# A change to a kernel

A Trainium2 kernel in raw Bass. Each change is traced through the code before it is run; then its result is given, and at the end why.

## The inputs

The reference program's inputs, by name, type and shape:

~~~text
x: float32 [2, 256, 256]
ctx_1024: float32 [2, 4096, 256]
mask_BxS2_bk0: bool [2, 4096]
mask_BxS2_ik0: int32 [2, 4096]
L0_xattn_Wq: float32 [256, 256]
L0_xattn_bq: float32 [256]
L0_xattn_Wk: float32 [256, 256]
L0_xattn_bk: float32 [256]
L0_xattn_Wv: float32 [256, 256]
L0_xattn_bv: float32 [256]
L0_xattn_Wo: float32 [256, 256]
L0_xattn_bo: float32 [256]
L0_attn_scale1: float32 [256]
L0_attn_scale2: float32 [256]
L0_attn_gamma: float32 [256]
L0_attn_qkv_w: float32 [768, 256]
L0_attn_proj_w: float32 [256, 256]
L0_attn_proj_b: float32 [256]
L0_attn_conv1_w: float32 [512, 256]
L0_attn_conv1_b: float32 [512]
L0_attn_conv2_w: float32 [256, 512]
L0_attn_conv2_b: float32 [256]
L0_ffn_w1_w: float32 [1024, 256]
L0_ffn_w1_s: float32 [1024]
L0_ffn_w2_w: float32 [1024, 256]
L0_ffn_w2_s: float32 [1024]
L0_ffn_h1_w: float32 [1024, 1024]
L0_ffn_h1_s: float32 [1024]
L0_ffn_h2_w: float32 [1024, 1024]
L0_ffn_h2_s: float32 [1024]
L0_ffn_w3_w: float32 [256, 1024]
L0_ffn_w3_s: float32 [256]
L1_xattn_Wq: float32 [256, 256]
L1_xattn_bq: float32 [256]
L1_xattn_Wk: float32 [256, 256]
L1_xattn_bk: float32 [256]
L1_xattn_Wv: float32 [256, 256]
L1_xattn_bv: float32 [256]
L1_attn_Wq: float32 [256, 256]
L1_attn_Wk: float32 [256, 256]
L1_attn_Wv: float32 [256, 256]
L1_attn_gamma: float32 [1]
L1_ffn_gate_w: float32 [8, 256]
L1_ffn_w_gate: float32 [8, 128, 256]
L1_ffn_w_up: float32 [8, 128, 256]
L1_ffn_w_down: float32 [8, 256, 128]
L2_xattn_Wq: float32 [256, 256]
L2_xattn_bq: float32 [256]
L2_xattn_Wk: float32 [256, 256]
L2_xattn_bk: float32 [256]
L2_xattn_Wv: float32 [256, 256]
L2_xattn_bv: float32 [256]
L2_attn_W_k: float32 [256, 256]
L2_attn_W_v: float32 [256, 256]
L2_attn_W_o: float32 [256, 256]
L2_ffn_router_w: float32 [256, 8]
L2_ffn_router_b: float32 [8]
L2_ffn_routed_w1: float32 [8, 256, 128]
L2_ffn_routed_w3: float32 [8, 256, 128]
L2_ffn_routed_w2: float32 [8, 128, 256]
L2_ffn_shared_w1: float32 [2, 256, 128]
L2_ffn_shared_w3: float32 [2, 256, 128]
L2_ffn_shared_w2: float32 [2, 128, 256]
L3_xattn_q_w: float32 [256, 256]
L3_xattn_q_b: float32 [256]
L3_xattn_k_w: float32 [256, 256]
L3_xattn_k_b: float32 [256]
L3_xattn_v_w: float32 [256, 256]
L3_xattn_v_b: float32 [256]
L3_attn_Wq: float32 [256, 256]
L3_attn_Wk: float32 [256, 256]
L3_attn_Wv: float32 [512, 256]
L3_attn_Wg: float32 [512, 256]
L3_attn_Wo: float32 [256, 512]
L3_attn_gnorm_w: float32 [128]
L3_ffn_wq: float32 [256, 256]
L3_ffn_bq: float32 [256]
L3_ffn_wk: float32 [256, 256]
L3_ffn_bk: float32 [256]
L3_ffn_wv: float32 [256, 256]
L3_ffn_bv: float32 [256]
L3_ffn_wo: float32 [256, 256]
L3_ffn_bo: float32 [256]
L3_ffn_ln1_g: float32 [256]
L3_ffn_ln1_b: float32 [256]
L3_ffn_ln2_g: float32 [256]
L3_ffn_ln2_b: float32 [256]
L3_ffn_wr: float32 [256, 8]
L3_ffn_w1: float32 [8, 256, 1024]
L3_ffn_b1: float32 [8, 1024]
L3_ffn_w2: float32 [8, 1024, 256]
L3_ffn_b2: float32 [8, 256]
~~~

## The kernel

This version passes the check below. Parts that the changes do not touch are left out, as marked.

~~~python
import itertools
from contextlib import ExitStack
import numpy as np
import concourse.bass as bass
from concourse import mybir
ALU = mybir.AluOpType
ACT = mybir.ActivationFunctionType
F32 = mybir.dt.float32
BF16 = mybir.dt.bfloat16
U8 = mybir.dt.uint8
I32 = mybir.dt.int32
F32R = mybir.dt.float32r
AX = mybir.AxisListType.X
T = 512
KEYS = 4096
# ... lines 16 to 50 left out
    def then_inc(self, *a):
        return self
# ... lines 53 to 57 left out
class Program:
# ... lines 59 to 61 left out
    def inc(self, what, *point, by=1):
        what = f"{self.name}_{what}"
        self.count[what] = self.count.get(what, 0) + by
        assert self.at.get(point, (what,))[0] == what, point
        self.latest = self.at[point] = (what, self.count[what])
        return self.semaphore(what), by
# ... lines 68 to 71 left out
    def lands(self, what, *point):
        return self.inc(what, *point, by=16)
    def end(self, stage):
        self.at["end", self.name, stage] = self.latest
    def wait_ge(self, *points):
        need = {}
        for p in points:
            if p is None:
                continue
            what, value = self.at.get(p, (None, 0))
            assert what or type(self.e) is Silent, p
            if value > max(self.seen.get(what, 0), need.get(what, 0)):
                need[what] = value
        for what, value in need.items():
            self.seen[what] = value
            self.e.wait_ge(self.semaphore(what), value)
    def wait_last(self):
        what, value = self.latest
# ... lines 90 to 110 left out
        before = [p for b in slot for p in self.banks.busy.get(b, ())]
# ... lines 112 to 126 left out
def perceiver(nc, pack, x_in, ctx_n, ctx_t, mask0, mask1, rows9, out):
    with ExitStack() as ctx:
# ... lines 129 to 131 left out
        def both(name, shape):
# ... lines 133 to 135 left out
        CT, CTr = both("CT", [128, 2, 8192])
        CN, CNr = both("CN", [128, 64, 256])
        X = sb("X", [128, 4, 256])
        H, Hr = both("H", [128, 4, 256])
        HT, HTr = both("HT", [128, 2, 512])
        CST = sb("CST", [128, SPAN["c"][1]])
        SM = sb("SM", [128, 1200])
        AR, ARr = both("AR", [128, 15640])
        CNf = CN[:].rearrange("p a b -> p (a b)")
        CNrf = CNr[:].rearrange("p a b -> p (a b)")
        CTf = CT[:].rearrange("p a b -> p (a b)")
# ... lines 147 to 154 left out
        def view(base, off, *shape):
            n = int(np.prod(shape))
            a = base[:, off:off + n]
            if len(shape) == 2:
                a = a.rearrange("p (a b) -> p a b", b=shape[1])
            if len(shape) == 3:
                a = a.rearrange("p (a b c) -> p a b c", b=shape[1], c=shape[2])
            if len(shape) == 4:
                a = a.rearrange("p (a b c d) -> p a b c d", b=shape[1], c=shape[2], d=shape[3])
            return a
# ... lines 165 to 214 left out
        def norm_dve(dv, s, src, dst, mv, rs, *points, name="h", scale=1.0, eps=1e-5):
# ... lines 216 to 220 left out
            for i in range(4):
                dv.wait_ge((name + "_rs", s))
                ve.tensor_scalar(dst[:, i, :], src[:, i, :], mv[:, i, 0:1], rs[:, i:i + 1], ALU.subtract,
# ... lines 224 to 239 left out
                ac.e.activation(junk[:, i, :], src[:, i, :], ACT.Square, accum_out=ss[:, i:i + 1]).then_inc(
                    *ac.inc("square", name + "_ss", s, i))
            ac.wait_ge((name + "_inv", s))
            ac.e.activation(rs, rs, ACT.Sqrt).then_inc(*ac.inc("root", name + "_rs", s))
        def rms_dve(dv, s, name, src, dst, ss, rs):
            ve = dv.e
            dv.wait_ge(*[(name + "_ss", s, i) for i in range(4)])
            ve.tensor_scalar(rs, ss, 1.0, 0.0, ALU.mult, ALU.add).then_inc(*dv.inc("norm", name + "_var", s))
            dv.wait_ge((name + "_var", s))
            ve.reciprocal(rs, rs).then_inc(*dv.inc("norm", name + "_inv", s))
            for i in range(4):
                dv.wait_ge((name + "_rs", s))
                ve.tensor_scalar(dst[:, i, :], src[:, i, :], rs[:, i:i + 1], None, ALU.mult).then_inc(
                    *dv.inc("norm", name, s, i))
        def turn_pe(pe, s, name, src, rows, gone):
            for i in range(4):
                b, before = PB.take((name, s, i), *gone(i))
                pe.wait_ge(*before, (rows, s, i), ("cst",))
                pe.e.transpose(PS[:, b, 0:128], src[:, i, 0:128], ident)
                pe.e.transpose(PS[:, b, 128:256], src[:, i, 128:256], ident).then_inc(
                    *pe.inc("turned", name + "_ps", s, i))
        def turn_out(pr, s, name, dst, which):
            for i in range(which, 4, 2):
                pr.wait_ge((name + "_ps", s, i))
                copy = pr.e.copy if which else pr.e.tensor_copy
                copy(dst[:, :, tok(i)], bank(name, s, i)[:, 0:256].rearrange("p (k t) -> p k t", k=2)).then_inc(
                    *pr.inc("turn", name, s, i))
        def turn_all(pe, s, name, src, rows):
            turn_pe(pe, s, name, src, rows, lambda i: [(name, s, i)])
        def add_row_pool(pl, s, row, *points):
            for i in range(4):
                pl.wait_ge(*points)
                pl.e.tensor_tensor(X[:, i, :], X[:, i, :], row, ALU.add).then_inc(*pl.inc("row", "row", s, i))
        def add_x_dve(dv, s, i, use, *points):
            dv.wait_ge(*points)
            dv.e.tensor_tensor(X[:, i, :], bank(*use)[:, 0:256], X[:, i, :], ALU.add).then_inc(*dv.inc("x", "x", s, i))
            x_done(dv, s, i, ("x", s, i))
        W9, w9_load = placed("s9", CNf, 9216)
# ... lines 278 to 283 stand in the diff
        Wq9, Wk9, Wv9 = mat(W9["Wq"], 2), mat(W9["Wk"], 2), mat(W9["Wv"], 2)
        kd9 = nc.dram_tensor("k_tiles", (2, 2, 128, 4, KEYS), F32, kind="Internal").ap()
        vd9 = nc.dram_tensor("v_ones", (128, 2, 16, 576), F32, kind="Internal").ap()
        md9 = nc.dram_tensor("mask_row", (2, KEYS), F32, kind="Internal").ap()
        KEY_JOBS = [(b, m, c) for b in range(2) for m in range(2) for c in range(8)]
        JOBS = {}
        upto = {"k": 0, "v": 0}
        for place, kinds in (("b1", "kvkv"), ("t1", "k"), ("s1a", "vv"), ("s1b", "vv"), ("s1c", "v"), ("h1", "v"),
                             ("t1b", "k"), ("b2", "kv"), ("t2", "k"), ("s2", "v"), ("b3", "kk"), ("t3", "k"),
                             ("h3", "v"), ("b4", "kv"), ("t4", "k"), ("b5", "kvk"), ("t5", "v"), ("h5", "v"),
                             ("b6", "kkkk"), ("t6", "k"), ("h6", "v"), ("b7", "kvk"), ("t7", "v"),
                             ("s7", "v"), ("b8", "kvkv"), ("t8", "k"), ("r8", "v"), ("b9", "vvk"),
                             ("t9", "k"), ("s9", "kvkvvv"), ("heads", "kvkvkvkvk")):
            JOBS[place] = []
            for kind in kinds:
                JOBS[place].append((kind, upto[kind]))
                upto[kind] += 1
        assert upto == {"k": 32, "v": 32}, upto
        START_V = [n for kind, n in JOBS["s9"] if kind == "v"]
        V_SLOT = [START_V.index(n) % 4 if n in START_V else n % 2 for n in range(32)]
        V_BEFORE = [max([m for m in range(n) if V_SLOT[m] == V_SLOT[n]], default=None) for n in range(32)]
        def job_halves(kind, n):
            if kind == "k":
                b2, m, c = KEY_JOBS[n]
                s0 = b2 * KEYS + c * 512
                return [(slice(0, 512), [(Wk9[:, kt, tok(m)], CT[:, kt, s0:s0 + 512])], kt == 0, kt == 1)
                        for kt in range(2)]
            return [(slice(y * 256, y * 256 + 256), [(CT[:, kt, (2 * n + y) * 128:(2 * n + y) * 128 + 128], Wv9[:, kt, :])
                                                     for kt in range(2)], True, True) for y in range(2)]
        def job_half_pe(pe, ring, kind, n, half):
            cols, pairs, first, final = job_halves(kind, n)[half]
            if half == 0:
                b, before = ring.take(("job", kind, n), ("job", kind, n))
                pe.wait_ge(*before, ("w", 9))
            z = mm(pe.e, bank("job", kind, n)[:, cols], pairs, first, final)
            if half:
                z.then_inc(*pe.inc("keys", "job_ps", kind, n))
        def job_pe(pe, ring, kind, n):
            for half in range(2):
                job_half_pe(pe, ring, kind, n, half)
        def jobs_pe(pe, place):
            for kind, n in JOBS.get(place, ()):
                job_pe(pe, PB, kind, n)
        def job_act(ac, kind, n):
            ps = bank("job", kind, n)
            if kind == "k":
                m = KEY_JOBS[n][1]
                ac.wait_ge(("job_ps", kind, n), ("stored", kind, n - 4) if n > 3 else None)
                ac.e.activation(KR9[n % 4], ps, ACT.Identity, bias=W9["bk"][:, m:m + 1]).then_inc(
                    *ac.inc("keys", "job", kind, n))
            else:
                slot, gone = V_SLOT[n], V_BEFORE[n]
                v = VS9[slot].rearrange("p (y c) -> p y c", y=2)[:, :, 0:272].rearrange("p y (h r) -> p y h r", r=17)
                ac.wait_ge(("job_ps", kind, n), ("v_ones", slot) if gone is None else ("stored", kind, gone))
                ac.e.copy(v[:, :, :, 0:16], ps.rearrange("p (y h r) -> p y h r", y=2, r=16)).then_inc(
                    *ac.inc("keys", "job", kind, n))
        def half_pe(pe, place, y):
            n = JOBS[place][0][1]
            b, before = PB.take(("half", n, y), ("job", "v", n) if y else ("half", n))
            pe.wait_ge(*before, ("w", 9))
            mm(pe.e, PS[:, b, 0:256], [(CT[:, kt, (2 * n + y) * 128:(2 * n + y) * 128 + 128], Wv9[:, kt, :])
                                       for kt in range(2)]).then_inc(
                *(pe.inc("keys", "job_ps", "v", n) if y else pe.inc("keys", "half_ps", n)))
        def half_act(ac, place, y):
            n = JOBS[place][0][1]
            v = VS9[V_SLOT[n]].rearrange("p (y c) -> p y c", y=2)[:, y, 0:272].rearrange("p (h r) -> p h r", r=17)
            ac.wait_ge(("job_ps", "v", n) if y else ("half_ps", n), ("stored", "v", V_BEFORE[n]))
            ac.e.copy(v[:, :, 0:16], bank("half", n, y)[:, 0:256].rearrange("p (h r) -> p h r", r=16)).then_inc(
                *(ac.inc("keys", "job", "v", n) if y else ac.inc("keys", "half", n)))
        def jobs_act(ac, jobs):
            for kind, n in jobs:
                job_act(ac, kind, n)
        def job_pool(pl, kind, n):
            if kind == "v":
                return
            ge, r, head = pl.e, KR9[n % 4], KH9[n % 2]
            pl.wait_ge(("job", kind, n), ("stored", kind, n - 2) if n > 1 else None)
# ... lines 361 to 367 stand in the diff
                pl.e.memset(v[:, :, 0:272].rearrange("p y (h r) -> p y h r", r=17)[:, :, :, 16], 1.0).then_inc(
                    *pl.inc("fill", "v_ones_h", k))
                pl.wait_last()
                pl.e.memset(v[:, :, 272:288], 1.0).then_inc(*pl.inc("fill", "v_ones", k))
                pl.wait_last()
        def jobs_pool(pl, place, *points):
            for kind, n in JOBS[place]:
                if kind == "k":
                    pl.wait_ge(*points)
                job_pool(pl, kind, n)
        def job_sp(sp, kind, n):
            if kind == "k":
                b2, m, c = KEY_JOBS[n]
                sp.wait_ge(("k_rest", 9, n))
# ... lines 382 to 388 stand in the diff
                    *sp.lands(f"v_out{V_SLOT[n]}", "stored", kind, n))
        def jobs_sp(sp, *places, kinds="vk"):
            for k in kinds:
                for place in places:
                    for kind, n in JOBS[place]:
                        if kind == k:
                            job_sp(sp, kind, n)
        def begin_pe(pe, s):
            jobs_pe(pe, f"b{s}")
            after(pe, s)
        def begin_act(ac, s, rs, name="h"):
            jobs_act(ac, JOBS[f"b{s}"][:1])
            after(ac, s)
            norm_act(ac, s, rs, name)
            jobs_act(ac, JOBS[f"b{s}"][1:])
        OB = H
        W0, w0_load = placed("s0", AR, 13312)
        M_AT = 11367
        MB = view(CNf, M_AT, 2048).bitcast(BF16)
        MW = [view(CNf, M_AT + 2048 + 1024 * k, 1024).bitcast(I32) for k in range(2)]
        MU = [w.bitcast(U8) for w in MW]
        SC, TR, MR = banks.ring((0, 1), (2, 3)), banks.ring((4,), (5,)), banks.ring((6,), (7,))
        OR = banks.ring((0,), (1,), (2,), (3,))
        def tile_of(g):
            return 2 * (g // 8) + g % 2
        def part_of(g):
            return g % 8 // 2
        def chunk_of(g, h):
            return 8 * (g // 8) + 2 * part_of(g) + h
        def last_use(k):
            return 8 * (k // 8) + 2 * (k % 8 // 2) + 1, k % 2
        def xattn(s, W, scale, places, masked):
            sm_begin()
            rs_n, st, mv = sm(4), sm(4, 6), sm(4, 2)
            Wq, Wk, Wv = (mat(W[k], 2) for k in ("Wq", "Wk", "Wv"))
            w_at, ct_at, pt_at, p_at, cn_at = places
            CTH, CTR = ([view(ARr, ct_at + 2048 * k + o, 2, 512) for k in range(3)] for o in (0, 1024))
# ... lines 426 to 429 left out
            CNH = [view(a, o, 4, 256) for a, o in ((CNrf, 8192), (ARr, cn_at), (ARr, cn_at + 1024))]
# ... lines 431 to 552 left out
            def rest_of_context(pr, k, *pieces):
                pr.wait_ge(("cth", s, k))
                for kt, c in pieces or [(slice(0, 2), slice(0, 512))]:
                    z = pr.e.tensor_tensor(CTR[k % 3][:, kt, c], context_t(k)[:, kt, c], CTHf[k % 3][:, kt, c],
                                           ALU.subtract)
                z.then_inc(*pr.inc("rest", "ctr", s, k))
            def dve_part(dv):
# ... lines 560 to 579 left out
                for m in range(2):
                    dv.wait_ge(("qnh", s, m))
                    ve.tensor_tensor(QNR[:, m, :], bank("q2", s, m), QNHf[:, m, :], ALU.subtract).then_inc(
# ... lines 583 to 634 left out
                def rest_of_weights(g, h):
                    u = 2 * g + h
                    dv.wait_ge(("pth", s, g, h))
                    ve.tensor_tensor(PTR[u % 3], bank("pt", s, g, h), PTHf[u % 3], ALU.subtract).then_inc(
# ... lines 639 to 681 left out
            def act_part(ac):
                ae = ac.e
                def split_t(k):
                    ac.wait_ge(("ct", k // 2), ("s_ps", s, *last_use(k - 3)) if k > 2 else None)
                    ae.copy(CTH[k % 3], context_t(k)).then_inc(*ac.inc("head", "cth", s, k))
                def split_n(k):
                    ac.wait_ge(("cn", s, k // 8, k % 8 // 2), ("mix", s, *last_use(k - 3)) if k > 2 else None)
                    ae.copy(CNH[k % 3], context_n(k, CN)).then_inc(*ac.inc("head", "cnh", s, k))
# ... lines 690 to 760 left out
            def pool_part(pl):
                def split_n(k):
                    pl.wait_ge(("cnh", s, k))
                    for y in range(4):
                        z = pl.e.tensor_tensor(context_n(k, CNr)[:, y, :], context_n(k, CN)[:, y, :], CNHf[k % 3][:, y, :],
                                               ALU.subtract)
# ... lines 767 to 789 left out
        def load_context(sp, s, b):
            for q in range(4):
                if s or b:
                    sp.wait_ge(("mix", s, 2 * q + 1, 1) if b else ("hp_ps", 1, 7) if s == 3 else ("mix", s - 3, 9 + 2 * q, 1))
                sp.e.dma_start(CN[:, q * 8:q * 8 + 8, :], ctx_n[:, b * 32 + q * 8:b * 32 + q * 8 + 8, :]).then_inc(
                    *sp.lands(f"cn{q}", "cn", s, b, q))
        def sync_0(sp):
            se = sp.e
            se.dma_start(*cst_load).then_inc(*sp.lands("cst", "cst"))
            se.dma_start(X[:], x_in.rearrange("b (i p) d -> p (b i) d", p=128)).then_inc(*sp.lands("x_in", "x_in"))
            se.dma_start(*w0_load).then_inc(*sp.lands("w0", "w", 0))
            for b in range(2):
                se.dma_start(MW[b], mask0[b:b + 1, :].partition_broadcast(128)).then_inc(*sp.lands(f"mu{b}", "mu", b))
                for q in range(4 * b, 4 * b + 4):
                    se.dma_start(CT[:, :, q * 1024:q * 1024 + 1024], ctx_t[:, :, q * 1024:q * 1024 + 1024]).then_inc(
                        *sp.lands(f"ct{q}", "ct", q))
                if b == 0:
                    load_context(sp, 0, 0)
            se.dma_start(*w9_load).then_inc(*sp.lands("w9", "w", 9))
            se.dma_start(MI9.rearrange("p (b t) -> p b t", b=2), mask1.rearrange("b (p t) -> p b t", p=128)).then_inc(
                *sp.lands("mask1", "mask1"))
            load_context(sp, 0, 1)
            sp.wait_ge(("s_ps", 0, 15, 1))
            se.dma_start(*qkv_load).then_inc(*sp.lands("w1", "w", 1))
            se.dma_start(*s1_load).then_inc(*sp.lands("w1b", "wb", 1))
            for q in range(2):
                at = SPAN["s2"][0] + 2048 * q
                sp.wait_ge(("mix", 0, 9 + 2 * q, 1))
                se.dma_start(CNf[:, 2048 * q:2048 * q + 2048], pack[:, at:at + 2048]).then_inc(*sp.lands(f"w12_{q}", "w12", q))
        def sync_1(sp):
            sp.wait_ge(("mask_row",))
            sp.e.dma_start(md9.rearrange("b (p t) -> p b t", p=128), MB9.bitcast(F32).rearrange("p (b t) -> p b t", b=2)).then_inc(
                *sp.lands("mask_out", "mask_out"))
# ... lines 823 to 841 left out
        def pe_1(pe):
# ... lines 843 to 857 left out
            for b2, m in bm:
                b, before = PB.take(("km", 1, b2, m), ("km", 1, b2, m), ("ksum", 1, b2, m))
# ... lines 860 to 864 left out
            for b2, m in bm:
                q = QF1[:, m, b2 * 256:b2 * 256 + 256]
                b, before = PB.take(("at", 1, b2, m), ("at", 1, b2, m))
                pe.wait_ge(*before, ("km", 1, b2, m), ("ks", 1, b2, m), ("q", 1, 0), ("q", 1, 1))
# ... lines 869 to 895 left out
        def dve_1(dv):
# ... lines 897 to 910 left out
            for b2, m in bm:
                ps = bank("km", 1, b2, m)
                c = ksum[:, 2 * b2 + m:2 * b2 + m + 1]
                dv.wait_ge(("km_ps", 1, b2, m))
                ve.tensor_tensor(KM1[:, b2, m, :], ps[:, 0:128], W1["bd16"], ALU.mult).then_inc(
                    *dv.inc("mixed", "km", 1, b2, m))
# ... lines 917 to 976 left out
        def pool_1(pl):
            ge = pl.e
            weights_pool_1(pl)
            pl.wait_ge(*w1)
            ge.tensor_tensor(W1["pb"], W1["pb"], W1["gamma"], ALU.mult).then_inc(*pl.inc("row", "pbg", 1))
            ge.tensor_tensor(W1["c2b"], W1["c2b"], W1["gamma"], ALU.mult).then_inc(*pl.inc("row", "c2g", 1))
            for i in range(4):
                pl.wait_ge(("h", 1, i), ("pbg", 1))
                ge.tensor_tensor(HB1[:, i, :], H[:, i, :], W1["pb"], ALU.add).then_inc(*pl.inc("row", "hb", 1, i))
            jobs_pool(pl, "b1", *[("zt", 1, i, 1) for i in range(4)])
            jobs_pool(pl, "t1")
            for i in range(4):
                pl.wait_ge(("yh", 1, i), *[("z2", 1, j) for j in range(4)])
                ge.tensor_tensor(Y1[:, i, :], Y1[:, i, :], X[:, i, :], ALU.add).then_inc(*pl.inc("row", "xy", 1, i))
            for i in range(4):
                pl.wait_ge(("xy", 1, i), ("c2g", 1))
                ge.tensor_tensor(Y1[:, i, :], Y1[:, i, :], W1["c2b"], ALU.add).then_inc(*pl.inc("row", "xyb", 1, i))
# ... lines 994 to 1001 left out
        W12R = [view(CNrf, 2048 * k, 2, 1024) for k in range(2)]
        W12H = [view(CNrf, 4096 + 2048 * k, 2, 1024) for k in range(2)]
        HF2 = [view(a, 0, 8, 512) for a in (AR, CNf, AR)]
        HR2 = [view(a, 0, 8, 512) for a in (ARr, CNrf, ARr)]
        HH2 = [view(a, 4096, 8, 512) for a in (ARr, CNrf, ARr)]
# ... lines 1007 to 1009 left out
        HTH2, HTR2 = view(CNrf, 8192, 2, 512), HTr
        W3F = [Hf, HT[:].rearrange("p a b -> p (a b)")]
        W3R = [Hrf, HTr[:].rearrange("p a b -> p (a b)")]
        W3H = [CNrf[:, 8192:9216], ARr[:, 14336:15360]]
# ... lines 1014 to 1019 left out
        def turn_rest_dve(dv, s, head, dst):
            for i in range(4):
                dv.wait_ge(("hth", s, i))
                dv.e.tensor_tensor(dst[:, :, tok(i)], bank("ht", s, i)[:, 0:256].rearrange("p (k t) -> p k t", k=2),
                                   head[:, :, tok(i)].bitcast(F32), ALU.subtract).then_inc(*dv.inc("turn", "ht", s, i))
# ... lines 1025 to 1060 left out
        def dve_2(dv):
# ... lines 1062 to 1065 left out
            def rest_of_hidden(l, m):
                dv.wait_ge(("hh", l, m))
                ve.tensor_tensor(HR2[l][:, m, :], HF2[l][:, m, :], HH2[l][:, m, :].bitcast(F32), ALU.subtract).then_inc(
                    *dv.inc("rest", "hr", l, m))
            def rest_of_layer(n):
                dv.wait_ge(("hwh", n))
                ve.tensor_tensor(HWR[n % 3], HWF[n % 3], HWH[n % 3].bitcast(F32), ALU.subtract).then_inc(
# ... lines 1073 to 1095 left out
        def act_2(ac):
# ... lines 1097 to 1101 left out
            def head_of_layer(n):
                ac.wait_ge(("hw", n), ("hp_ps", (n - 3) // 8, (n - 3) % 8) if n > 2 else None)
                ae.copy(HWH[n % 3], HWF[n % 3]).then_inc(*ac.inc("head", "hwh", n))
# ... lines 1105 to 1128 left out
        def weights_pool_1(pl):
            pl.wait_ge(("mix", 0, 15, 1))
            for k in range(8):
                raw, c = CNf[:, 512 * k:512 * k + 512], slice(512 * k, 512 * k + 512)
                head = CNrf[:, 4096 + 512 * k:4608 + 512 * k]
                pl.wait_ge(("w12", k // 4))
                pl.e.tensor_copy(head, raw).then_inc(*pl.inc("split", "w12h", k))
                pl.wait_ge(("w12h", k))
                pl.e.tensor_tensor(CNrf[:, c], raw, head.bitcast(F32), ALU.subtract).then_inc(
                    *pl.inc("split", "w12r", k))
        def weights_pool_2(pl):
            for j in range(2):
                for k in range(2):
                    c = slice(512 * k, 512 * k + 512)
                    pl.wait_ge(("w3", 2, j), ("u_ps", 2, 7))
                    pl.e.tensor_copy(W3H[j][:, c], W3F[j][:, c]).then_inc(*pl.inc("split", "w3h", j, k))
                    pl.wait_ge(("w3h", j, k))
                    z = pl.e.tensor_tensor(W3R[j][:, c], W3F[j][:, c], W3H[j][:, c].bitcast(F32), ALU.subtract)
                    z.then_inc(*(pl.inc("split", "w3r", j) if k else pl.inc("split", "w3r_half", j)))
# ... lines 1148 to 1153 left out
        def sync_2(sp):
# ... lines 1155 to 1157 left out
            se.dma_start(SC2, pack[:, s0 + 6144:s0 + SPAN["s2"][1]]).then_inc(*sp.lands("w2s", "w2s", 2))
            def layer(n):
# ... lines 1160 to 1162 left out
                se.dma_start(HWF[n % 3], pack[:, at:at + 1024]).then_inc(*sp.lands(f"hw{n % 3}", "hw", n))
# ... lines 1164 to 1166 left out
            se.dma_start(W3F[0], pack[:, s0 + 4096:s0 + 5120]).then_inc(*sp.lands("w23_0", "w3", 2, 0))
            jobs_sp(sp, "b2", "t2")
            sp.wait_ge(("u_ps", 2, 7))
            se.dma_start(W3F[1], pack[:, s0 + 5120:s0 + 6144]).then_inc(*sp.lands("w23_1", "w3", 2, 1))
# ... lines 1171 to 1175 left out
            se.dma_start(*w3_load).then_inc(*sp.lands("w3", "w", 3))
# ... lines 1177 to 1179 left out
        def sync_3(sp):
# ... lines 1181 to 1184 left out
            sp.e.dma_start(*w4_load).then_inc(*sp.lands("w4", "w", 4))
# ... lines 1186 to 1278 left out
        def sync_4(sp):
            after(sp, 4)
            sp.e.dma_start(*w5_load).then_inc(*sp.lands("w5", "w", 5))
# ... lines 1282 to 1329 left out
        def experts(s, W, WR, n, n_gated, R, RT, work, gate_first, HTH, HTR, GUH, DH):
# ... lines 1331 to 1397 left out
            def rows_rest_dve(dv):
                dv.wait_ge(("hth", s))
                for kt in range(2):
                    z = dv.e.tensor_tensor(HTR[kt], HT[:, kt, :], HTH[:, kt, :].bitcast(F32), ALU.subtract)
                z.then_inc(*dv.inc("rest", "htr", s))
            def dve_part(dv):
# ... lines 1404 to 1408 left out
                for e in range(n):
# ... lines 1410 to 1427 left out
                    if e < n - 1:
                        dv.wait_ge(("hh", s, e))
                        ve.tensor_tensor(HBR[e % 3], h, HBH[e % 2].bitcast(F32), ALU.subtract).then_inc(
# ... lines 1431 to 1437 left out
            def rows_head_act(ac):
                ac.wait_ge(*ht_all(s))
                ac.e.copy(HTH, HT[:]).then_inc(*ac.inc("head", "hth", s))
            def head_gate_up(ac, e):
                if e < n:
                    ac.wait_ge(late(e), ("u_ps", s, e - 2) if e > 2 else None)
                    ac.e.copy(GUH[e % 2][:, 0:256], W[f"g{e}"])
                    ac.e.copy(GUH[e % 2][:, 256:512], W[f"u{e}"]).then_inc(*ac.inc("head", "guh", s, e))
            def head_down(ac, e):
                if e < n - 1:
                    ac.wait_ge(late(e), ("down", s, e - 3) if e > 2 else None)
                    ac.e.copy(DH[e % 3], W[f"d{e}"]).then_inc(*ac.inc("head", "dh", s, e))
            def act_part(ac):
# ... lines 1451 to 1456 left out
                for e in range(n):
# ... lines 1458 to 1470 left out
                    if e < n - 1:
                        ac.wait_ge(ready(e), ("down", s, e - 2) if e > 1 else None)
                        ae.copy(HBH[e % 2], HB[e % 3]).then_inc(*ac.inc("head", "hh", s, e))
                if gate_first:
                    half_act(ac, f"h{s}", 1)
            def rest_gate_up(dv, e):
                if e < n:
                    dv.wait_ge(("guh", s, e))
                    for k, kind in enumerate("gu"):
                        z = dv.e.tensor_tensor(WR[f"{kind}{e}"], W[f"{kind}{e}"],
                                               GUH[e % 2][:, 256 * k:256 * k + 256].bitcast(F32), ALU.subtract)
                    z.then_inc(*dv.inc("rest", "gur", s, e))
            def rest_down(dv, e):
                if e < n - 1:
                    dv.wait_ge(("dh", s, e))
                    dv.e.tensor_tensor(WR[f"d{e}"], W[f"d{e}"], DH[e % 3].bitcast(F32), ALU.subtract).then_inc(
# ... lines 1487 to 1496 left out
        pe_experts_5, dve_experts_5, act_experts_5, rows_rest_5, rows_head_5 = experts(
            5, W5, WR5, 8, 8, R5, RT5, 2322, True, view(CNrf, 8192, 2, 512),
# ... lines 1499 to 1509 left out
        def dve_5(dv):
# ... lines 1511 to 1528 left out
            ve.tensor_tensor(rest5, rw5, parts5[:, :, 0], ALU.subtract).then_inc(*dv.inc("route", "rw_rest", 5))
            ve.tensor_tensor(parts5[:, :, 1], rw5, parts5[:, :, 0], ALU.subtract).then_inc(*dv.inc("route", "rw_p1", 5))
# ... lines 1531 to 1533 left out
            ve.tensor_tensor(parts5[:, :, 2], rest5, parts5[:, :, 1], ALU.subtract).then_inc(
# ... lines 1535 to 1556 left out
        def sync_5(sp):
            after(sp, 5)
            sp.e.dma_start(*w6_load).then_inc(*sp.lands("w6", "w", 6))
# ... lines 1560 to 1563 left out
        def sync_6(sp):
# ... lines 1565 to 1568 left out
            sp.e.dma_start(*w7_load).then_inc(*sp.lands("w7", "w", 7))
# ... lines 1570 to 1589 left out
        def attention(s, QP, KP, VP, CTX, PT, RC, dsel, scale, ready, out, extra=(None, None), free=None,
# ... lines 1591 to 1593 left out
            def pe_score(pe, u):
# ... lines 1595 to 1603 left out
                z.then_inc(*pe.inc("attend", "st_ps", s, u))
# ... lines 1605 to 1641 left out
            def act_part(ac):
                for what, u in attention_steps():
                    b2, g, cols = of_unit(u)
                    if what == "score":
                        for y in range(2):
                            b = banks.of("st", s, u, y)[0]
                            ac.wait_ge(("st_ps", s, u), ("mix", s, u - R) if u >= R else None)
# ... lines 1649 to 1773 left out
        def sync_7(sp):
            se = sp.e
            after(sp, 7)
            se.dma_start(*w8_load).then_inc(*sp.lands("w8", "w", 8))
# ... lines 1778 to 1802 left out
        def dve_8(dv):
# ... lines 1804 to 1816 left out
            ve.tensor_tensor(ex8, top8b, top8, ALU.subtract).then_inc(*dv.inc("route", "under", 8))
# ... lines 1818 to 1834 left out
            ve.tensor_tensor(rest8, w8, parts8[:, :, 0, :], ALU.subtract).then_inc(*dv.inc("route", "w_rest", 8))
            ve.tensor_tensor(parts8[:, :, 1, :], w8, parts8[:, :, 0, :], ALU.subtract).then_inc(
                *dv.inc("route", "w_p1", 8))
            dv.wait_ge(("w_rest", 8), ("w_p1", 8))
            ve.tensor_tensor(parts8[:, :, 2, :], rest8, parts8[:, :, 1, :], ALU.subtract).then_inc(
                *dv.inc("route", "w_p2", 8))
            dv.wait_ge(("w_p2", 8), ("oh2", 8))
            for n, oh in enumerate((oh8, oh8b)):
                ve.tensor_tensor(R8[:, :, 24 * n:24 * n + 24].rearrange("p a (k e) -> p a k e", k=3),
                                 oh.unsqueeze(2).to_broadcast([128, 4, 3, 8]),
                                 parts8[:, n].rearrange("p k a -> p a k").unsqueeze(3).to_broadcast([128, 4, 3, 8]),
                                 ALU.mult).then_inc(*dv.inc("route", "R", 8))
            dve_experts_8(dv)
            dv.end(8)
        def act_8(ac):
            begin_act(ac, 8, s8_rs)
            warm(ac, ACT.Exp)
            turn_out(ac, 8, "ht", HT, 1)
            rows_head_8(ac)
            jobs_act(ac, JOBS["t8"])
            ac.wait_ge(("under", 8))
            ac.e.activation(ex8, ex8, ACT.Exp).then_inc(*ac.inc("route", "ex", 8))
            warm(ac, ACT.Silu)
            jobs_act(ac, JOBS["r8"])
            act_experts_8(ac)
            end_act(ac, 8)
        VP9 = view(CNf, 0, 32, 288)
        def pool_8(pl):
            jobs_pool(pl, "b8", ("R", 8))
            jobs_pool(pl, "t8")
            pl.end(8)
        def sync_8(sp):
            after(sp, 8)
            sp.e.dma_start(*w8_late).then_inc(*sp.lands("w8b", "late", 8))
            jobs_sp(sp, "b8", "t8", "r8")
            fixed_rows(sp, 0)
            for i in range(2):
                fetch(sp, i, ("job_ps", "k", 15), ("job_ps", "v", 15))
            for q in range(4):
                sp.wait_ge(*[("stored", "v", n) for n in range(16)])
                sp.e.dma_start(CNf[:, 2304 * q:2304 * q + 2304], vd9[:, 0, 4 * q:4 * q + 4, :]).then_inc(
                    *sp.lands(f"v_in{q}", "v_in", 0, q))
        sm_begin()
        s9_rs = sm(4)
        MX9, ri9 = sm(2, 2, 2, 4), sm(2, 2, 2)
# ... lines 1880 to 1886 stand in the diff
        RT9 = [view(AR, o + 512 * k, 512) for k in range(2)]
        CX9 = [view(AR, o + 1024 + 256 * k, 256) for k in range(2)]
        o += 1536
        MM9 = view(AR, o, 2, 2, 128)
        PT9 = [view(a, 0, 4, 256) for a in (Hf, HT[:].rearrange("p a b -> p (a b)"), AR[:, 12288:13312],
                                            AR[:, o + 512:o + 1536], CTf[:, 10240:11264], CTf[:, 11264:12288])]
        SEL9 = mat(W9["select"], 2)
        AHEAD = 10
        def of_pair(p):
            return p // 8, p % 8, slice((p // 8) * 256, (p // 8) * 256 + 256)
        jobs, PAIR_JOBS = list(JOBS["heads"]), {}
        for p in range(5):
            PAIR_JOBS[8 * p + 1] = jobs.pop(0)
            if jobs:
                PAIR_JOBS[8 * p + 5] = jobs.pop(0)
        assert not jobs
        def start_steps():
            jobs = list(JOBS["s9"])
            for u in range(2 * AHEAD):
                if u == 0:
                    yield "select", 0, 0
                    yield ("job", *jobs.pop(0))
                yield "best", u // 2, u % 2
                if u == 8:
                    yield "select", 1, 0
                if u % 2 and jobs:
                    yield ("job", *jobs.pop(0))
                if u == 15:
                    yield "best_rows", 0, 0
                if u == 17:
                    yield "turn_rows", 0, 0
            assert not jobs
        def pair_steps():
            for g in range(128):
                p, k = g // 8, g % 8
                if g + AHEAD < 128:
                    yield "beside", g, 0
# ... lines 1924 to 1927 left out
                    yield "beside", g, 1
                    if g:
                        yield "mix", 2 * g - 1, 0
                else:
                    yield "both", g, 0
                    yield "both", g, 1
# ... lines 1934 to 1949 left out
        def pe_9(pe):
            te = pe.e
            begin_pe(pe, 9)
            def best_bank(g, e):
                b, before = BP9.take(("best", 9, g, e), ("best", 9, g, e))
                pe.wait_ge(*before, ("km", g // 2), ("qm", g // 8 % 8))
                return b
            def best(g, e, b, y):
                b2, pr, _ = of_pair(g // 8)
                c = 2 * (g % 8 // 2) + y
                return te.matmul(PS[:, b + y, :], QQ9[ROWS9[e], pr, tok(2 * b2 + g % 2)],
                                 KB9[g // 8 % 3][ROWS9[e], c * 512:c * 512 + 512], start=True, stop=True,
# ... lines 1962 to 1966 left out
            def score(p, s, e, b, z):
                _, pr, cols = of_pair(p)
                c = 2 * s + z
                return te.matmul(PS[:, b, z * 256:z * 256 + 256], KB9[p % 3][ROWS9[e], c * 128:c * 128 + 128],
                                 QQ9[ROWS9[e], pr, cols], start=True, stop=True, skip_group_check=True)
            def best_beside(g, e, p, s):
                b = best_bank(g, e)
                for y in range(2):
# ... lines 1975 to 1977 left out
                    score(p, s + y, 1 - e, bs, 1).then_inc(*pe.inc("score", "st_ps", 9, p, s + y, 1 - e))
                last.then_inc(*pe.inc("best", "best_ps", 9, g, e))
            def both(p, s):
# ... lines 1981 to 1986 left out
                a.then_inc(*pe.inc("score", "st_ps", 9, p, s, 0))
                b.then_inc(*pe.inc("score", "st_ps", 9, p, s, 1))
# ... lines 1989 to 1993 left out
            def select(n):
# ... lines 1995 to 2001 left out
                z.then_inc(*pe.inc("proj", "sel_ps", n))
# ... lines 2003 to 2024 left out
            for what, n, k in pair_steps():
                if what == "beside":
                    best_beside(n + AHEAD, k, n // 8, 2 * (n % 8))
                if what == "both":
                    both(n // 8, 2 * (n % 8) + k)
# ... lines 2030 to 2050 left out
        def dve_9(dv):
# ... lines 2052 to 2062 left out
            def best_rows(p):
                a = p % 2
                to = MM9[:, a].rearrange("p i (e c) -> p e i c", e=2)
                dv.wait_ge(("best", 9, 8 * p + 7, 0), ("best", 9, 8 * p + 7, 1), ("mm", 9),
                           ("row_ps", 9, p - 2) if p > 1 else None)
                ve.tensor_reduce(to[:, :, :, 32], MX9[:, a], AX, ALU.max).then_inc(*dv.inc("best", "mxs", 9, p))
# ... lines 2069 to 2075 left out
            for m in range(2):
                dv.wait_ge(("q_ps", 9, m))
                ve.tensor_scalar(RT9[m], bank("q", 9, m), W9["bq"][:, m:m + 1], 0.25, ALU.add, ALU.mult).then_inc(
                    *dv.inc("split", "q_scaled", m))
                dv.wait_ge(("q_head", m))
                ve.tensor_tensor(QP9[:, 1, m, :], RT9[m], QP9[:, 0, m, :].bitcast(F32), ALU.subtract).then_inc(
                    *dv.inc("split", "q_rest", m))
            for what, n, k in itertools.chain(start_steps(), pair_steps()):
                if what == "best":
                    best(n, k)
                if what == "beside":
# ... lines 2087 to 2105 left out
        def act_9(ac):
# ... lines 2107 to 2111 left out
            for m in range(2):
                ac.wait_ge(("q_scaled", m), ("job_ps", "k", 15), ("job_ps", "v", 15))
                ae.copy(QP9[:, 0, m, :], RT9[m]).then_inc(*ac.inc("split", "q_head", m))
            def exp(p, s, e):
                i = 16 * p + s
                ac.wait_ge(("st_ps", 9, p, s, e), ("mix", 9, (i - 6) // 16, (i - 6) % 16) if i > 5 else None)
                if i == 3:
                    ac.wait_ge(*[("stored", "v", max(m for m in START_V if V_SLOT[m] == slot)) for slot in (2, 3)])
                ae.activation(PT9[i % 6][:, 2 * e:2 * e + 2, :],
                              bank("st", 9, p, s, e).rearrange("p (c q) -> p c q", c=2), ACT.Exp).then_inc(
                    *ac.inc("exp", "e", 9, p, s, e))
            def exp_both(p, s):
                i, b = 16 * p + s, banks.of("st", 9, p, s, 2)[0]
                ac.wait_ge(("st_ps", 9, p, s, 0), ("st_ps", 9, p, s, 1), ("mix", 9, (i - 6) // 16, (i - 6) % 16))
                ae.activation(PT9[i % 6], PS[:, b:b + 2, :].rearrange("p e (c q) -> p (e c) q", c=2), ACT.Exp).then_inc(
                    *ac.marks("exp", [("e", 9, p, s, e) for e in range(2)]))
            for what, n, k in start_steps():
                if what == "job":
                    job_act(ac, n, k)
                if what == "select":
                    for pr in range(4 * n, 4 * n + 4):
                        ac.wait_ge(("sel_ps", n))
                        ae.activation(QQ9[:, pr, :], bank("sel", pr), ACT.Identity, bias=W9["ones2"]).then_inc(*ac.inc("proj", "qm", pr))
            for what, n, k in pair_steps():
                if what == "beside":
                    exp(n // 8, 2 * (n % 8), 1 - k)
                    exp(n // 8, 2 * (n % 8) + 1, 1 - k)
                if what == "both":
                    exp_both(n // 8, 2 * (n % 8) + k)
                if what == "job":
                    job_act(ac, n, k)
                if what == "mix" and n % 16 == 15:
                    p = n // 16
                    ac.wait_ge(("mix", 9, p, 15), ("fin_ps", 9, p - 2) if p > 1 else None)
                    ae.copy(CX9[p % 2], PS[:, 7, 0:256]).then_inc(*ac.inc("mixed", "cx", 9, p))
            end_act(ac, 9)
        def pool_9(pl):
            after(pl, 9)
            values_ones(pl, (2, 3))
# ... lines 2151 to 2165 stand in the diff
                    b2, pr, _ = of_pair(n)
                    x = X[:, 2 * b2:2 * b2 + 2, 32 * pr:32 * pr + 32]
                    pl.wait_ge(("fin_out", 9, n), ("fin", 9, n - 1) if n else ("row", 9, 3))
                    pl.e.tensor_tensor(x, x, t9[n % 2].rearrange("p i e r -> p i (e r)"), ALU.add).then_inc(
                        *pl.inc("mixed", "fin", 9, n))
            pl.end(9)
        W10, w10_load = placed("s10", CTf, 4096, None, "Wo")
        W10b, w10_more = placed("s10", CTf, 12288, "Wo")
        W10.update(W10b)
        W10_PIECES = [(to[:, c:min(c + 1024, to.shape[1])], src[:, c:min(c + 1024, to.shape[1])])
                      for to, src in (w10_load, w10_more) for c in range(0, to.shape[1], 1024)]
        W10_AT = {81 + 2 * i: piece for i, piece in enumerate(W10_PIECES)}
        def fixed_rows(sp, b2):
            rows = kd9[b2].rearrange("m (h d) s t -> (m h) d s t", d=16)
            sp.wait_ge(("mask_out",), *[("stored", "k", 16 * b2 + c) for c in range(16)])
            for d, row in ((0, md9[b2:b2 + 1, :]), (8, rows9)):
                sp.e.dma_start(rows[:, d, 0, :], row.to_broadcast([16, KEYS])).then_inc(
                    *sp.lands("fixed_rows", "fixed_rows", b2))
        def fetch(sp, i, *points):
# ... lines 2185 to 2203 stand in the diff
            jobs_sp(sp, "b9", kinds="v")
            fetch(sp, 2)
            fetch(sp, 3)
            jobs_sp(sp, "b9", "t9", kinds="k")
            for n, job in enumerate(JOBS["s9"]):
                job_sp(sp, *job)
                if n < 5:
                    fetch(sp, 4 + n)
            for what, n, k in pair_steps():
                if what == "beside" and n == 37 and k == 0:
                    fixed_rows(sp, 1)
                if what in ("beside", "both") and n % 2 == 0 and n and k == 0 and n // 2 + 8 < 64:
                    fetch(sp, n // 2 + 8)
                if what == "job":
                    job_sp(sp, n, k)
                if what == "mix" and n // 16 == 7:
                    i = n % 16
                    sp.wait_ge(("mix", 9, 7, i), *[("stored", "v", j) for j in range(16, 32)])
                    se.dma_start(CNf[:, 576 * i:576 * i + 576], vd9[:, 1, i, :]).then_inc(
                        *sp.lands(f"v_in{i // 4}", "v_in", 1, i // 4))
                if what == "beside" and k == 0 and n in W10_AT:
                    sp.wait_ge(("job_ps", "k", 31), ("job_ps", "v", 31), ("st_ps", 9, n // 8, 2 * (n % 8) - 1, 0))
                    se.dma_start(*W10_AT[n]).then_inc(*sp.lands("w10", "w", 10))
        sm_begin()
        s10_rs = sm(4)
        ss10, rr10 = sm(4, 4), sm(4, 4)
        RQ, RK = view(CNf, 0, 2, 512), view(CNf, 1024, 2, 512)
        VV, GG10, OO = view(CNf, 2048, 4, 512), view(CNf, 4096, 4, 512), view(CNf, 6144, 4, 512)
        AT10, OT10 = view(CNf, 8192, 8, 512), view(CNf, 12288, 4, 512)
        tA, tB = view(CNf, 14336, 512), view(CNf, 14848, 512)
        cos, sin = (W10[k].unsqueeze(1).to_broadcast([128, 2, 256]) for k in ("cos", "sin"))
        dec10 = W10["decay"].rearrange("p (j h t) -> p j h t", j=2, h=4)
        turned10 = [("Wq", "Wqs", RQ, 0.125, 0), ("Wq", "Wqs", RQ, 0.125, 1), ("Wk", "Wks", RK, 1.0, 0),
                    ("Wk", "Wks", RK, 1.0, 1)]
        bh = [(b, h) for b in range(2) for h in range(4)]
        def two(a):
            return a.rearrange("p (b t) -> p b t", b=2)
# ... lines 2241 to 2383 left out
        ER = [view(CTf, 0, 4096), view(CTf, 8192, 4096), view(AR, 11100, 4096), view(CTf, 4096, 4096)]
        def load_expert(sp, e, *points):
            s0 = SPAN["s11e"][0] + e * 4096
            sp.wait_ge(*points)
            sp.e.dma_start(ER[e % 4], pack[:, s0:s0 + 4096]).then_inc(*sp.lands(f"expert{e % 4}", "ew", e))
        def sync_10(sp):
            after(sp, 10)
            sp.e.dma_start(*w11_load).then_inc(*sp.lands("w11", "w", 11))
# ... lines 2392 to 2430 left out
        D11 = [view(CNrf, 9472 + 1024 * k, 4, 256) for k in range(2)]
        H11H, H11R = view(CNrf, 11520, 4, 256), view(CNrf, 12544, 4, 256)
# ... lines 2433 to 2581 left out
        def dve_11(dv):
# ... lines 2583 to 2598 left out
            for i in range(4):
                dv.wait_ge(("h_rs", 11))
                ve.tensor_scalar(H[:, i, :], X[:, i, :], xmv[:, i, 0:1], r2[:, i:i + 1], ALU.subtract, ALU.mult).then_inc(
# ... lines 2602 to 2607 left out
            for i in range(4):
                dv.wait_ge(("x1_rs", 11))
                ve.tensor_scalar(X1[:, i, :], X[:, i, :], xmv[:, i, 0:1], r1[:, i:i + 1], ALU.subtract, ALU.mult).then_inc(
# ... lines 2611 to 2616 left out
            for k, u in enumerate(UNITS11):
                to = MM11[:, k % 2].rearrange("p i (j r) -> p j i r", r=32)[:, :, :, 16]
                for y in range(2):
                    b = banks.of("best", 11, u, y)[0]
                    dv.wait_ge(("best_ps", 11, u), ("row_ps", 11, UNITS11[k - 2]) if k > 1 else ("mm", 11))
                    ve.tensor_reduce(to[:, 2 * y:2 * y + 2, :],
# ... lines 2623 to 2666 left out
            ve.tensor_tensor(pr11, lg11, up8(mxl11), ALU.subtract).then_inc(*dv.inc("route", "under", 11))
# ... lines 2668 to 2686 left out
            for what, e in expert_steps():
# ... lines 2688 to 2694 left out
                if what == "weights":
# ... lines 2696 to 2711 left out
                    ve.tensor_tensor(GP11[:, :, :, 1], GG11, GP11[:, :, :, 0], ALU.subtract).then_inc(
                        *dv.inc("route", "gp1", 11))
                    ve.tensor_tensor(rest11, GG11, GP11[:, :, :, 0], ALU.subtract).then_inc(
                        *dv.inc("route", "gp_rest", 11))
                    dv.wait_ge(("gp1", 11), ("gp_rest", 11))
                    ve.tensor_tensor(GP11[:, :, :, 2], rest11, GP11[:, :, :, 1], ALU.subtract).then_inc(
# ... lines 2718 to 2726 left out
                if what == "result":
# ... lines 2728 to 2732 left out
                    if e < 7:
                        dv.wait_ge(("y2", e), ("yp", e, 0))
                        ve.tensor_tensor(YB11[p], YG11[p], YP11[p][:, 0, :], ALU.subtract).then_inc(
                            *dv.inc("expert", "y_rest", e))
                        ve.tensor_tensor(YP11[p][:, 1, :], YG11[p], YP11[p][:, 0, :], ALU.subtract).then_inc(
                            *dv.inc("expert", "yp", e, 1))
                        dv.wait_ge(("y_rest", e), ("yp", e, 1))
                        ve.tensor_tensor(YP11[p][:, 2, :], YB11[p], YP11[p][:, 1, :], ALU.subtract).then_inc(
# ... lines 2741 to 2804 left out
        def pool_11(pl):
            ge = pl.e
# ... lines 2807 to 2809 left out
            ge.memset(MM11, 0.0).then_inc(*pl.inc("fill", "mm", 11))
            pl.wait_last()
            ge.tensor_copy(TRIU11, CS["triu"]).then_inc(*pl.inc("fill", "counts", 11))
            pl.wait_last()
            ge.tensor_copy(ONES11, CS["ones"]).then_inc(*pl.inc("fill", "counts", 11))
            for i in range(4):
                pl.wait_ge(*[("x1", 11, k) for k in range(4)], *h_all(11), ("w", 11), ("mq", 11, 7))
                ge.tensor_tensor(X1[:, i, :], X1[:, i, :], W11["bo"], ALU.add).then_inc(*pl.inc("row", "x1b", i))
            for i in range(4):
                pl.wait_ge(("h11", "11b", i), ("y_ps", 11, 3))
                ge.tensor_copy(H11H[:, i, :], H[:, i, :]).then_inc(*pl.inc("split", "h11h", i))
            for i in range(4):
                pl.wait_ge(("h11h", i))
                ge.tensor_tensor(H11R[:, i, :], H[:, i, :], H11H[:, i, :].bitcast(F32), ALU.subtract).then_inc(
                    *pl.inc("split", "h11r", i))
            for i in range(4):
                pl.wait_ge(("x2", i))
                ge.tensor_tensor(X[:, i, :], X[:, i, :], X2[:, i, :], ALU.add).then_inc(*pl.inc("row", "x_x2", i))
# ... lines 2828 to 2891 left out
        def sync_program(sp):
# ... lines 2893 to 2905 left out
            for q in range(2):
                sp.wait_ge(("x", 11, q))
                sp.e.dma_start(rows[:, 2 * q:2 * q + 2, :], X[:, 2 * q:2 * q + 2, :]).then_inc(*sp.lands("out", "out", q))
# ... lines 2909 to 2918 left out
            sync_program(Program("sp", eng, semaphore, at))
# ... lines 2920 to 3044 left out
    b2 = _row(a[L + "b2"].reshape(-1))
# ... lines 3046 to 3085 left out
~~~

## The check

Each version is built for the chip and then run in the instruction-level simulator with its race detector on. The run must end, and the outputs must be finite and agree with the reference within bounds. A version can fail by a data race, a semaphore race, a deadlock, NaN or inf, wrong values, a read of memory that it has not written, or a refusal by the build. The simulator fills memory that was never written with NaN and refuses most reads of bytes that still belong to an earlier tile.

## Change 1, to the kernel above

~~~diff
--- before.py
+++ after.py
@@ -278,6 +278,7 @@
         o = 9216 + SPAN["s9"][1]
         KR9 = [view(CNf, o + 512 * k, 512) for k in range(4)]
         KH9 = [view(CNrf, o + 2048 + 512 * k, 512) for k in range(2)]
+        KX9 = [view(CNrf, o + 512 * k, 512) for k in range(4)]
         VS9f = CNf[:, o + 3584:o + 4736]
         VS9 = [VS9f[:, 576 * k:576 * k + 576] for k in range(2)] + [AR[:, 14336 + 576 * k:14912 + 576 * k] for k in range(2)]
         MI9, MB9 = view(CNf, o + 4736, 64).bitcast(I32), CNrf[:, o + 4800:o + 4864]
@@ -361,7 +362,7 @@
             pl.wait_last()
             ge.tensor_copy(head, r).then_inc(*pl.inc("split", "k_head", 9, n))
             pl.wait_last()
-            ge.tensor_tensor(r, r, head.bitcast(F32), ALU.subtract).then_inc(*pl.inc("split", "k_rest", 9, n))
+            ge.tensor_tensor(KX9[n % 4], r, head.bitcast(F32), ALU.subtract).then_inc(*pl.inc("split", "k_rest", 9, n))
         def values_ones(pl, slots):
             for k in slots:
                 v = VS9[k].rearrange("p (y c) -> p y c", y=2)
@@ -382,7 +383,7 @@
                 to = kd9[b2, m, :, :, c * 512:c * 512 + 512]
                 head = KH9[n % 2].bitcast(F32).unsqueeze(1).to_broadcast([128, 3, 512])
                 sp.e.dma_start(to[:, 0:3, :], head).then_inc(*sp.lands(f"k_out{n % 2}", "stored", kind, n))
-                sp.e.dma_start(to[:, 3, :], KR9[n % 4]).then_inc(*sp.lands(f"k_out{n % 2}", "stored", kind, n))
+                sp.e.dma_start(to[:, 3, :], KX9[n % 4].bitcast(F32)).then_inc(*sp.lands(f"k_out{n % 2}", "stored", kind, n))
             else:
                 sp.wait_ge(("job", kind, n))
                 sp.e.dma_start(vd9[:, n // 16, n % 16, :], VS9[V_SLOT[n]]).then_inc(
@@ -1880,7 +1881,6 @@
         t9 = [sm(2, 2, 16) for _ in range(2)]
         QQ9 = view(ARr, 0, 8, 512)
         KB9 = [a[:, off:off + 4096] for a, off in ((CTrf, 0), (ARr, 4096), (ARr, 8192))]
-        ST9 = [CTf[:, 8192 + 1024 * k:9216 + 1024 * k] for k in range(2)]
         ROWS9 = [slice(64 * e, 64 * e + 64) for e in range(2)]
         QP9 = view(ARr, 8192, 2, 2, 512)
         o = 12288
@@ -2151,15 +2151,9 @@
             add_row_pool(pl, 9, W9["bv"], *h_all(9))
             jobs_pool(pl, "b9")
             jobs_pool(pl, "t9")
-            for i in range(4):
-                keys_pool(pl, i)
             for n, job in enumerate(JOBS["s9"]):
                 job_pool(pl, *job)
-                if n < 5:
-                    keys_pool(pl, 4 + n)
             for what, n, k in pair_steps():
-                if what in ("beside", "both") and n % 2 == 0 and n and k == 0 and n // 2 + 8 < 64:
-                    keys_pool(pl, n // 2 + 8)
                 if what == "job":
                     job_pool(pl, n, k)
                 if what == "finish":
@@ -2185,19 +2179,16 @@
             p, q = i // 4, i % 4
             b2, pr, _ = of_pair(p)
             a = 32 * (pr % 4)
+            if p == 0:
+                sp.wait_ge(("job_ps", "k", 15), ("job_ps", "v", 15))
+            if p == 2:
+                sp.wait_ge(("sel_ps", 1))
+            if p > 2:
+                sp.wait_ge(*[("st_ps", 9, p - 3, 4 * q + 3, e) for e in range(2)])
             sp.wait_ge(("km", i - 2) if i > 1 else None, ("fixed_rows", b2), *points)
-            sp.e.dma_start(ST9[i % 2], kd9[b2, pr // 4, a:a + 32, :, 1024 * q:1024 * q + 1024].rearrange(
-                "r s t -> (r s) t")).then_inc(*sp.lands(f"km{i % 2}", "staged", i))
-        def keys_pool(pl, i):
-            p, q = i // 4, i % 4
-            if p == 0:
-                pl.wait_ge(("job_ps", "k", 15), ("job_ps", "v", 15))
-            if p == 2:
-                pl.wait_ge(("sel_ps", 1))
-            if p > 2:
-                pl.wait_ge(*[("st_ps", 9, p - 3, 4 * q + 3, e) for e in range(2)])
-            pl.wait_ge(("staged", i))
-            pl.e.tensor_copy(KB9[p % 3][:, 1024 * q:1024 * q + 1024], ST9[i % 2]).then_inc(*pl.inc("keys", "km", i))
+            sp.e.dma_start(KB9[p % 3][:, 1024 * q:1024 * q + 1024].bitcast(F32),
+                           kd9[b2, pr // 4, a:a + 32, :, 1024 * q:1024 * q + 1024].rearrange("r s t -> (r s) t")).then_inc(
+                *sp.lands(f"km{i % 2}", "km", i))
         def sync_9(sp):
             se = sp.e
             after(sp, 9)
~~~

### Trace

1. Hunks in order.
 - Setup: `KX9 = [view(CNrf, o + 512 * k, 512) ...]`, four float32r views at the offsets of `KR9`.
 - `job_pool`: the subtraction writes `KX9[n % 4]`, not `r`.
 - `job_sp`: row 3 of `k_tiles` is sent from `KX9[n % 4].bitcast(F32)`.
 - Stage 9 setup: `ST9` (CTf 8192 to 10239) goes.
 - `pool_9`: all `keys_pool` calls go.
 - `fetch`: gains the three waits of `keys_pool`, writes `KB9[p % 3]` directly, and lands `("km", i)` on `km0`/`km1` by 16. `keys_pool` and `("staged", i)` go.

2. Is `KX9` new storage or the bytes of `KR9`? CT and CN each take 64 KiB per partition, so separate twins would need 256 KiB, above the 224 KiB of a partition. The map agrees: `KH9` in CNrf is at o+2048, just after `KR9` in CNf. `KX9[k]` is therefore `KR9[k]` under another dtype. The subtraction stays in place with equal offsets, and no space is added.

3. Who orders those bytes? For n=0, ACT writes `KR9[0]`, Pool copies the head and subtracts after `pl.wait_last()`, then signals `k_rest`. SP waits `("k_rest", 9, n)` before both stores. For n=4, ACT waits `("stored", kind, n - 4)` before reusing slot 0; for n=31 it waits on 27. The point carries the later count of the two stores. The alias adds no unwaited access.

4. Do the numbers change? Formerly row 3 went to DRAM as full fp32 and the copy into float32r `KB9` rounded it. Now the subtraction writes float32r and the DMA carries those bits. Head rows came from `KH9`, already float32r. The mask row comes from `MB9`, a CNrf view. `rows9` comes from outside, and its contents are in lines left out, so its rounding cannot be checked. The printed lines show no larger numerical change.

5. Is the new DMA legal? The Trainium skill's DMA page says a float32r destination always casts, which only GpSimd may issue. Here the destination is `.bitcast(F32)`, and the source `kd9` is F32, so SP copies without a cast. The shape is [128, 1024] on both sides: 32 rows times 4 parts gives 128. The store source is bitcast likewise. Whether the builder demands a float32r producer for the matmul reading `KB9` is not stated by the Trainium skill, and remains a risk.

6. `fetch` for p=0, i=0..3, into CTf 0 to 4095. That is kt=0, tokens 0 to 4095. K jobs 0 to 15 read batch 0, and V job n reads tokens 256n to 256n+255, so V 0 to 15 read the same tokens. The moved wait `("job_ps", "k", 15), ("job_ps", "v", 15)` closes those reads. Fetches 0 and 1 now write this area already in `sync_8`, earlier than Pool did. Could stage 8 hold something there? The placement of `w8_load` is in lines left out; the printed views at CT belong to the context and to stages 9 and later.

7. p=1, i=4..7, into ARr 4096 to 8191, with no explicit branch. What did Pool know that SP might lack? Pool had `after(pl, 9)`, the row additions and its earlier jobs. `sync_9` starts with `after(sp, 9)`, and fetch 4 follows `job_sp` of the first `s9` job, of kind k. That job waits `k_rest`, signalled by Pool after all that earlier work. The missing branch is covered.

8. p=2, i=8..11, into ARr 8192 to 12287. `QP9` occupies 8192 to 10239 and is read by the selects. `if p == 2: sp.wait_ge(("sel_ps", 1))` closes it. Can SP hang there? Fetch 8 is called after the fifth `s9` job is stored (n=4). Select 1 comes at u=8, before the sixth job at u=9. By then PE has needed only bests with g up to 4, hence `km` 0 to 2, and fetches up to 7 were issued before. The wait closes no cycle through the sixth job.

9. p=3, i=12: SP waits `("st_ps", 9, 0, 3, e)` for both e. Score s=3, z=1 reads up to column (2·3+2)·128=1024, the end of piece 0. For i=15, s=15 reaches 4096. For i=63, p=15 and q=3, it waits on p=12, s=15. Bests of the old pair run ten groups ahead of those scores, and the TensorE page says matmuls complete in program order. The WAR hazard closes for all pieces.

10. Does this block SP too long? The loop calls `fetch(sp, n // 2 + 8)`. Its score belongs to group 2i-23, and with i=n/2+8 that is n-7. At n=8, i=12, group 1. At n=110, i=63, group 103. The first best using piece i has g=2i=n+16, run at step n+6. So SP waits for an earlier step than the one needing the fetch; its stores at lower n are already passed. No deadlock appears.

11. Semaphores. Values are 16 for i=0 and 1, 32 for i=2 and 3, 512 for i=62 and 63. Before issuing i, SP waits `("km", i - 2)`, so each semaphore has one transfer in flight, as the DMA page advises. PE waits `("km", g // 2)` for g=0..127, touching every i on both parities. Scores follow those bests on PE. `inc` asserts one name per point, and `km{i%2}` satisfies it.

12. DRAM order and removed waits. `("fixed_rows", b2)` remains in `fetch`, and `fixed_rows` waits all sixteen K stores of its batch. Batch 1 rows are sent at n=37, while the first batch 1 fetch, i=32, comes at n=48. Of the waits removed from Pool, `staged` has no remaining job, and the others now stand before the DMA. Pool's `finish` keeps `fin_out` and `fin`.

13. Forecast. The riskiest new access is the DMA over `KB9[p % 3]`, closed by the `st_ps` wait on both halves for p-3, and by `sel_ps` and `job_ps` for the first fills. Left as doubts are a builder rule on float32r producers, and an unprinted stage 8 use of CTf 0 to 2047. No printed line shows a fault, so a pass is expected.

Verdict before the run: it passes the check (chance of passing: 72 in 100).

### Result

The version passed the check. It also gave the right result on a Trainium2 chip.

## Why change 1 passed

A near version read memory that it had not written, or went out of bounds:

~~~text
RuntimeError: Attempt to read data for sbuf tensor CN (id: 8) accessed memory that's potentially conflicting with
  - CNr (line 130, 
~~~

From that version to this one:

~~~diff
--- before.py
+++ after.py
@@ -384,5 +384,5 @@
                 head = KH9[n % 2].bitcast(F32).unsqueeze(1).to_broadcast([128, 3, 512])
                 sp.e.dma_start(to[:, 0:3, :], head).then_inc(*sp.lands(f"k_out{n % 2}", "stored", kind, n))
-                sp.e.dma_start(to[:, 3, :], KR9[n % 4]).then_inc(*sp.lands(f"k_out{n % 2}", "stored", kind, n))
+                sp.e.dma_start(to[:, 3, :], KX9[n % 4].bitcast(F32)).then_inc(*sp.lands(f"k_out{n % 2}", "stored", kind, n))
             else:
                 sp.wait_ge(("job", kind, n))
~~~

The break came closest at the fourth row sent to `k_tiles`. `KX9` and `KR9` use the same offsets, `o + 512 * k`, in `CNrf` and `CNf`. The message shows that the simulator treats `CN` and `CNr` as conflicting tensors, although the lines of `both` are left out.

After the change Pool writes the rest through `KX9[n % 4]`, so those bytes belong to `CNr`. The rule comes from the message and the stated check: bytes last written under one tensor are refused to most reads under the other, a DMA store's included. The near version still stored from `KR9[n % 4]`, a `CN` view, and was refused with "Attempt to read data for sbuf tensor CN". The message is cut off before it names the instruction; the store is the reader, since it is the only line that differs and the version with it changed passed.

The line that holds is `sp.e.dma_start(to[:, 3, :], KX9[n % 4].bitcast(F32))`: it reads under the writer's name, and the bitcast keeps an fp32 source. In the kernel before the change the subtraction wrote `r`, so writer and store both used `CN`.

When the slot is reused, ACT writes `KR9[n % 4]` anew after `("stored", kind, n - 4)`, and only then does Pool read `r` through `CN`.

The trace in hindsight. The outcome was right, but the risk the near run exposes was not weighed. Steps 2 and 3 found that `KX9` is `KR9` "under another dtype" and that the waits order it; neither asked under which tensor name the store reads after the write. Step 13 named the DMA into `KB9` as riskiest instead. The arithmetic of steps 10 and 11 recounts: group 2i-23 for i=63 is 103, and i=62 and 63 land at 512.

The pass settles the doubt about a float32r producer in step 5, and, for the runs made, the stage 8 use of `CTf` in step 6. Step 4 rested on the unprinted contents of `rows9`, steps 6 and 13 on the unprinted placement of `w8_load`. Step 2 inferred the aliasing from space, which the message supports.

To carry over. When a write moves to a second tensor over the same bytes, check that every later read, DMA stores included, uses the name last written, and that a write under the old name precedes any read under it.
